# A change to a kernel

A Trainium2 kernel in raw Bass. Each change is traced through the code before it is run; then its result is given, and at the end why.

## The inputs

The reference program's inputs, by name, type and shape:

~~~text
L0_attn_X: float32 [4, 512, 512]
L0_attn_ln_w: float32 [512]
L0_attn_ln_b: float32 [512]
L0_attn_W_in: float32 [512, 1536]
L0_attn_W_out: float32 [512, 512]
L0_ffn_gate_w: float32 [512, 64]
L0_ffn_bias: float32 [64]
L0_ffn_w_gate: float32 [64, 512, 192]
L0_ffn_w_up: float32 [64, 512, 192]
L0_ffn_w_down: float32 [64, 192, 512]
L0_ffn_ws_gate: float32 [512, 192]
L0_ffn_ws_up: float32 [512, 192]
L0_ffn_ws_down: float32 [192, 512]
~~~

## The kernel

This version passes the check below.

~~~python
from contextlib import ExitStack
import concourse.bass as bass
import numpy as np
from concourse import mybir
F32 = mybir.dt.float32
F32R = mybir.dt.float32r
BF16 = mybir.dt.bfloat16
U32 = mybir.dt.uint32
ALU = mybir.AluOpType
ACT = mybir.ActivationFunctionType
AX = mybir.AxisListType.X
D = 512
T = 2048
NT = 16
B = 4
S = 512
NH = 16
DH = 32
E = 64
K = 6
F = 192
FH = 96
CAP = 96
NG = 8
KG = 4
ROW = D + E
EPS = 1e-5
BIG = 3.0e38
SM = float(1.0 / np.sqrt(np.float32(DH)))
C_ID, C_UT, C_LM, C_IE, C_RB, C_TK, C_N = 0, 128, 256, 320, 384, 448, 464
def shape_constants():
    c = np.zeros((128, C_N), np.float32)
    p = np.arange(128)
    c[:, C_ID:C_ID + 128] = np.eye(128)
    c[:, C_UT:C_UT + 128] = p[:, None] < np.arange(128)[None, :]
    g = np.arange(NG)
    c[:, C_LM:C_LM + 64] = (g[None, :] < g[:, None]).astype(np.float32).reshape(1, 64)
    c[:, C_IE:C_IE + 64] = np.arange(E)[None, :]
    c[:, C_RB:C_RB + 64] = E * CAP - CAP * np.arange(E)[None, :]
    c[:, C_TK:C_TK + 16] = T - (np.arange(NT)[None, :] * 128 + p[:, None])
    rot = DH // 2
    inv = (np.float32(1.0) / np.float32(10000.0) ** (np.arange(0, rot, 2, dtype=np.float32) / np.float32(rot))).astype(np.float32)
    ang = np.repeat((np.arange(S, dtype=np.float32)[:, None] * inv[None, :]).astype(np.float32), 2, axis=-1)
    r = np.zeros((DH, 2, S), np.float32)
    r[:, 0, :] = 1.0
    r[:rot, 0, :] = np.cos(ang).T
    r[:rot, 1, :] = np.sin(ang).T * np.where(np.arange(rot) % 2 == 0, -1.0, 1.0)[:, None]
    return c, np.tile(r, (4, 1, 1)).astype(np.float32)
class Queues:
    def __init__(self, nc, ctx):
        self.items = {n: [] for n in ("pe", "act", "dve", "pool", "sp")}
        self.sem = {n: ctx.enter_context(nc.semaphore("done_" + n)) for n in self.items}
        self.count = dict.fromkeys(self.items, 0)
        self.dma_count = {}
        self.dma_last = {}
    def op(self, eng, fn, *waits):
        self.count[eng] += 1
        self.items[eng].append((fn, waits, self.sem[eng], 1))
        return ("done_" + eng, self.sem[eng], self.count[eng])
    def quiet(self, eng, fn, *waits):
        self.items[eng].append((fn, waits, None, 0))
    def dma(self, eng, name, sem, fn, *waits):
        self.dma_count[name] = self.dma_count.get(name, 0) + 16
        self.items[eng].append((fn, waits, sem, 16))
        self.dma_last[name] = (name, sem, self.dma_count[name])
        return self.dma_last[name]
    def wait(self, eng, *waits):
        self.items[eng].append((None, waits, None, 0))
    def all_done(self):
        return [("done_" + n, self.sem[n], v) for n, v in self.count.items() if v] + list(self.dma_last.values())
    def emit(self, eng, e):
        seen = {}
        for fn, waits, sem, by in self.items[eng]:
            for w in waits:
                for name, s, v in (w if isinstance(w, list) else [w]):
                    if seen.get(name, 0) < v:
                        e.wait_ge(s, v)
                        seen[name] = v
            if fn is not None:
                ins = fn(e)
                if sem is not None:
                    ins.then_inc(sem, by)
def macaron_kernel(nc, X_in, ln_w, ln_b, W_in, W_out, gate_w, bias, w_gate, w_up, w_down,
                   ws_gate, ws_up, ws_down, consts, rope, out):
    x_rows = X_in.rearrange("b s d -> (b s) d")
    o_rows = out.rearrange("b s d -> (b s) d")
    with ExitStack() as ctx:
        base = 16 * 1024 + 128
        names = {}
        def at(name, off, shape, dt=F32):
            names[name] = names.get(name, 0) + 1
            return nc.alloc_sbuf_tensor_at(f"{name}_{names[name]}", shape, dt, offset=base + off)
        def sem(name):
            return ctx.enter_context(nc.semaphore(name))
        KB = 1024
        X = at("X", 0, [128, NT, D])
        cst = at("cst", 32 * KB, [128, C_N])
        utb = at("utb", 34 * KB, [128, 128], BF16)
        onb = at("onb", 34 * KB + 256, [128, 128], BF16)
        biasb = at("biasb", 34 * KB + 512, [128, E])
        lnw = at("lnw", 34 * KB + 768, [128, 4])
        lnb = at("lnb", 34 * KB + 800, [128, 4])
        gw = at("gw", 35 * KB, [128, 4, E])
        wsgu = at("wsgu", 36 * KB, [128, 4, 2, F])
        wsd = at("wsd", 42 * KB, [128, 2, D])
        A0 = 46 * KB
        ident = cst[:, C_ID:C_ID + 128]
        ps = [ctx.enter_context(nc.psum_tensor(f"ps{i}", [128, 2, 512], F32)) for i in range(4)]
        def bank(i):
            return ps[i // 2][:, i % 2, :]
        q = Queues(nc, ctx)
        op, dma = q.op, q.dma
        s_x = [sem(f"s_x{g}") for g in range(4)]
        s_c = sem("s_c")
        s_ln = sem("s_ln")
        s_fw = sem("s_fw")
        s_aw = sem("s_aw")
        tx = [dma("sp", f"x{g}", s_x[g], lambda e, g=g: e.dma_start(
            X[:, 4 * g:4 * g + 4, :], x_rows[512 * g:512 * g + 512, :].rearrange("(i p) d -> p i d", p=128)))
            for g in range(4)]
        tc = dma("act", "c", s_c, lambda e: e.dma_start(cst[:, :], consts))
        tc = dma("act", "c", s_c, lambda e: e.dma_start(biasb[:, :], bias.partition_broadcast(128)))
        tc = dma("act", "c", s_c, lambda e: e.dma_start(gw[:, :, :], gate_w.rearrange("(p c) n -> p c n", c=4)))
        tfw = dma("act", "fw", s_fw, lambda e: e.dma_start(wsgu[:, :, 0, :], ws_gate.rearrange("(p c) n -> p c n", c=4)))
        tfw = dma("act", "fw", s_fw, lambda e: e.dma_start(wsgu[:, :, 1, :], ws_up.rearrange("(p c) n -> p c n", c=4)))
        tfw = dma("act", "fw", s_fw, lambda e: e.dma_start(wsd[0:FH, :, :], ws_down.rearrange("(c p) n -> p c n", c=2)))
        tln = dma("act", "ln", s_ln, lambda e: e.dma_start(lnw[:, :], ln_w.rearrange("(p c) -> p c", c=4)))
        tln = dma("act", "ln", s_ln, lambda e: e.dma_start(lnb[:, :], ln_b.rearrange("(p c) -> p c", c=4)))
        op("dve", lambda e: e.tensor_copy(utb[:, :], cst[:, C_UT:C_UT + 128]), tc)
        tcb = op("dve", lambda e: e.memset(onb[:, :], 1.0))
        t_x = [tx[i // 4] for i in range(NT)]
        def rstd(src_var, ve, sq, r, t, wait):
            a = op("dve", lambda e: e.tensor_scalar(ve, src_var, EPS, None, ALU.add), wait)
            b = op("act", lambda e: e.activation(sq, ve, ACT.Sqrt), a)
            c = op("dve", lambda e: e.reciprocal(r, sq), b)
            c = op("dve", lambda e: e.tensor_tensor(t, r, r, ALU.mult), c)
            c = op("dve", lambda e: e.tensor_tensor(t, t, ve, ALU.mult), c)
            c = op("dve", lambda e: e.tensor_scalar(t, t, -0.5, 1.5, ALU.mult, ALU.add), c)
            return op("dve", lambda e: e.tensor_tensor(r, r, t, ALU.mult), c)
        def ffn(n, t_x):
            NR = 7
            ring = [(at("gu", A0 + r * 10 * KB, [128, 4, 2, F]), at("wd", A0 + r * 10 * KB + 6 * KB, [FH, 2, D]))
                    for r in range(NR)]
            A1 = A0 + 70 * KB
            xnT = at("xnT", A1, [128, 4, T])
            XN = at("XN", A1 + 32 * KB, [128, 4, D])
            buf = [at("buf", A1 + j * 2304, [CAP, ROW]) for j in range(4)]
            o = A1 + 4 * 2304
            bufT = [at("bufT", o + j * 1536, [128, 4, CAP]) for j in range(2)]
            sg = [at("sg", o + 3072 + j * 768, [FH, 2, CAP]) for j in range(2)]
            hT = [at("hT", o + 4608 + j * 768, [FH, 2, CAP]) for j in range(2)]
            osb = [at("osb", o + 6144 + j * 2048, [CAP, D]) for j in range(3)]
            A2 = A1 + 40 * KB
            R = [at(f"R{j}", A2 + 4 * KB * j, [128, NT, E]) for j in range(7)]
            G = [at("G", A2 + 12 * KB * j, [128, K, D]) for j in range(2)]
            SELb = at("SELb", A2 + 28 * KB, [128, NT, E], BF16)
            CUMb = at("CUMb", A2 + 30 * KB, [128, NT, E], BF16)
            keyT = at("keyT", A2 + 32 * KB, [128, T // 2])
            sgs = at("sgs", A2 + 36 * KB, [FH, 2, S])
            hTs = at("hTs", A2 + 40 * KB, [FH, 2, S])
            A3 = A2 + 44 * KB
            BS = at("BS", A3, [128, NT, 6])
            MV = at("MV", A3 + 384, [128, NT, 2])
            VE = at("VE", A3 + 512, [128, NT])
            SQ = at("SQ", A3 + 576, [128, NT])
            RS = at("RS", A3 + 640, [128, NT])
            TM = at("TM", A3 + 704, [128, NT])
            V8 = at("V8", A3 + 768, [128, NT, 8])
            I8 = at("I8", A3 + 1280, [128, NT, 8], U32)
            SLOT = at("SLOT", A3 + 1792, [128, NT, 8], U32)
            i6 = at("i6", A3 + 2304, [128, NT])
            den = at("den", A3 + 2368, [128, NT])
            lst = at("lst", A3 + 2432, [128, CAP])
            cand = at("cand", A3 + 2816, [E, 2 * CAP])
            first = at("first", A3 + 3584, [E, CAP])
            tok = at("tok", A3 + 3968, [CAP, E], U32)
            tokf = at("tokf", A3 + 4224, [CAP, E])
            assert A3 + 4480 <= 207 * KB
            xn_d = nc.dram_tensor(f"xn_d{n}", [T, ROW], F32, kind="Internal").ap()
            out_d = nc.dram_tensor(f"out_d{n}", [E * CAP, D], F32, kind="Internal").ap()
            s_ring = [sem(f"s_ring{n}_{r}") for r in range(NR)]
            s_xn = [sem(f"s_xn{n}_{r}") for r in range(4)]
            s_w = sem(f"s_w{n}")
            s_buf = [sem(f"s_buf{n}_{r}") for r in range(4)]
            s_out = [sem(f"s_out{n}_{r}") for r in range(3)]
            s_g = [sem(f"s_g{n}_{r}") for r in range(2)]
            def load(x, *waits):
                gu, wd = ring[x % NR]
                nm, s = f"ring{n}_{x % NR}", s_ring[x % NR]
                dma("sp", nm, s, lambda e: e.dma_start(gu[:, :, 0, :], w_gate[x].rearrange("(p c) f -> p c f", c=4)), *waits)
                dma("sp", nm, s, lambda e: e.dma_start(gu[:, :, 1, :], w_up[x].rearrange("(p c) f -> p c f", c=4)))
                return dma("sp", nm, s, lambda e: e.dma_start(wd[:, :, :], w_down[x].rearrange("(c p) h -> p c h", c=2)))
            t_ring = {x: load(x) for x in range(NR)}
            tb, t_evT, t_lg, t_xnd = {}, {}, {}, {}
            for g in range(4):
                tiles = range(4 * g, 4 * g + 4)
                for i in tiles:
                    tb[i] = op("dve", lambda e, i=i: e.bn_stats(BS[:, i, :], X[:, i, :]), t_x[i])
                for i in tiles:
                    tb[i] = op("dve", lambda e, i=i: e.bn_aggr(MV[:, i, :], BS[:, i, :]), tb[i])
                gs = slice(4 * g, 4 * g + 4)
                tr = rstd(MV[:, gs, 1], VE[:, gs], SQ[:, gs], RS[:, gs], TM[:, gs], tb[4 * g + 3])
                for i in tiles:
                    w = [t_evT[i - 4], t_xnd[i - 4]] if i >= 4 else []
                    tn = op("dve", lambda e, i=i: e.tensor_scalar(XN[:, i % 4, :], X[:, i, :], MV[:, i, 0:1], RS[:, i:i + 1],
                                                                  ALU.subtract, ALU.mult), tr, *w)
                    t_xnd[i] = dma("act", f"xn{n}_{i % 4}", s_xn[i % 4], lambda e, i=i: e.dma_start(
                        xn_d[128 * i:128 * i + 128, 0:D], XN[:, i % 4, :]), tn)
                    w = [t_evT[i - 2]] if i >= 2 else []
                    for c in range(4):
                        tt = op("pe", lambda e, i=i, c=c: e.transpose(bank(i % 2)[:, 128 * c:128 * c + 128], XN[:, i % 4, c:D:4], ident),
                                tn, tc, *w)
                    t_evT[i] = op("act", lambda e, i=i: e.copy(xnT[:, :, 128 * i:128 * i + 128],
                                                               bank(i % 2).rearrange("p (c t) -> p c t", c=4)), tt)
                    for c in range(4):
                        t_lg[i] = op("pe", lambda e, i=i, c=c: e.matmul(
                            bank(2 + i // 8)[:, 64 * (i % 8):64 * (i % 8) + 64],
                            xnT[:, c, 128 * i:128 * i + 128], gw[:, c, :], start=(c == 0), stop=(c == 3)), t_evT[i])
            t_hs, t_up, t_sh, t_dn, t_shc = {}, {}, {}, {}, {}
            def shared_up(gq):
                w = [t_hs[gq - 1]] if gq else []
                for j in range(4):
                    for c in range(4):
                        t_up[gq] = op("pe", lambda e, j=j, c=c: e.matmul(
                            bank(4 + j)[0:FH, :], wsgu[:, c, j // 2, FH * (j % 2):FH * (j % 2) + FH],
                            xnT[:, c, S * gq:S * gq + S], start=(c == 0), stop=(c == 3)), tfw, t_evT[4 * gq + 3], *w)
            def shared_act(gq):
                w = [t_hs[gq - 1]] if gq else []
                a = op("act", lambda e: e.activation(sgs[:, :, :], ps[2][0:FH, :, :], ACT.Silu), t_up[gq], *w)
                w = [t_dn[gq - 1]] if gq else []
                t_hs[gq] = op("dve", lambda e: e.tensor_tensor(hTs[:, :, :], sgs[:, :, :], ps[3][0:FH, :, :], ALU.mult), a, *w)
            def shared_down(gq):
                for j in range(4):
                    i = 4 * gq + j
                    w = [t_shc[i - 2]] if i >= 2 else [t_evT[NT - 1]]
                    for h in range(2):
                        t_dn[gq] = op("pe", lambda e, j=j, i=i, h=h: e.matmul(
                            bank(i % 2), hTs[:, h, 128 * j:128 * j + 128], wsd[0:FH, h, :],
                            start=(h == 0), stop=(h == 1)), t_hs[gq], *w)
                    w = [t_sh[i - 4]] if i >= 4 else [t_xnd[NT - 4 + i]]
                    t_shc[i] = op("act", lambda e, i=i: e.activation(XN[:, i % 4, :], bank(i % 2), ACT.Copy, scale=0.5), t_dn[gq], *w)
                    t_sh[i] = op("pool", lambda e, i=i: e.tensor_tensor(X[:, i, :], X[:, i, :], XN[:, i % 4, :], ALU.add), t_shc[i])
            SC, SB, P1, P2, SEL, W, P3 = [r[:, :, :] for r in R]
            flat = lambda ap: ap.rearrange("p i e -> p (i e)")
            grp = lambda ap: ap.rearrange("p i (g j) -> p (i g) j", j=8)
            bE = lambda ap: ap.unsqueeze(2).to_broadcast([128, NT, E])
            cE = lambda o: cst[:, o:o + 64].unsqueeze(1).to_broadcast([128, NT, E])
            dv = lambda fn, *w: op("dve", fn, *w)
            TT = lambda o, a, b, f: (lambda e: e.tensor_tensor(o, a, b, f))
            shared_up(0)
            t_sc = op("act", lambda e: e.activation(SC.rearrange("p (a i) e -> p a (i e)", a=2), ps[1][:, :, :], ACT.Sigmoid), t_lg[NT - 1])
            shared_act(0)
            shared_up(1)
            shared_down(0)
            t = dv(TT(SB, SC, biasb[:, :].unsqueeze(1).to_broadcast([128, NT, E]), ALU.add), t_sc, tc)
            s8 = grp(SB)
            part = lambda ap, o, m, j: flat(ap)[:, o:o + m * j].rearrange("p (m j) -> p m j", j=j)
            h1, l1 = part(P1, 0, 128, 4), part(P1, 512, 128, 4)
            h2, l2, u2 = part(P2, 0, 128, 2), part(P2, 256, 128, 2), part(P2, 512, 128, 2)
            h3, l3, u3, gsum, rank, msk, neg = (flat(P3)[:, 128 * j:128 * j + 128] for j in range(7))
            dv(TT(h1, s8[:, :, 0::2], s8[:, :, 1::2], ALU.max), t)
            t = dv(TT(l1, s8[:, :, 0::2], s8[:, :, 1::2], ALU.min), t)
            dv(TT(h2, h1[:, :, 0::2], h1[:, :, 1::2], ALU.max), t)
            dv(TT(l2, h1[:, :, 0::2], h1[:, :, 1::2], ALU.min), t)
            t = dv(TT(u2, l1[:, :, 0::2], l1[:, :, 1::2], ALU.max), t)
            t = dv(TT(l2, l2, u2, ALU.max), t)
            dv(TT(h3, h2[:, :, 0], h2[:, :, 1], ALU.max), t)
            dv(TT(l3, h2[:, :, 0], h2[:, :, 1], ALU.min), t)
            t = dv(TT(u3, l2[:, :, 0], l2[:, :, 1], ALU.max), t)
            t = dv(TT(l3, l3, u3, ALU.max), t)
            t = dv(TT(gsum, h3, l3, ALU.add), t)
            G3 = gsum.rearrange("p (i g) -> p i g", g=NG)
            ga = G3.unsqueeze(2).to_broadcast([128, NT, NG, NG])
            gb = G3.unsqueeze(3).to_broadcast([128, NT, NG, NG])
            r4 = lambda ap: ap.rearrange("p i (g j) -> p i g j", j=NG)
            dv(TT(r4(P1), ga, gb, ALU.is_gt), t)
            t = dv(TT(r4(P2), ga, gb, ALU.is_equal), t)
            t = dv(TT(P2, P2, cE(C_LM), ALU.mult), t)
            t = dv(TT(P1, P1, P2, ALU.add), t)
            t = dv(lambda e: e.tensor_reduce(rank, grp(P1), AX, ALU.add), t)
            t = dv(lambda e: e.tensor_scalar(msk, rank, float(KG), None, ALU.is_lt), t)
            t = dv(lambda e: e.tensor_scalar(neg, msk, BIG, -BIG, ALU.mult, ALU.add), t)
            bg = lambda ap: ap.unsqueeze(2).to_broadcast([128, 128, 8])
            t = dv(TT(grp(P1), s8, bg(msk), ALU.mult), t)
            t = dv(TT(grp(P1), grp(P1), bg(neg), ALU.add), t)
            shared_act(1)
            for i in range(NT):
                tv = dv(lambda e, i=i: e.max(V8[:, i, :], P1[:, i, :]), t)
            for i in range(NT):
                ti = dv(lambda e, i=i: e.max_index(I8[:, i, :], V8[:, i, :], P1[:, i, :]), tv)
            t = dv(lambda e: e.tensor_copy(i6[:, :], I8[:, :, K - 1]), ti)
            dv(TT(P2, cE(C_IE), bE(i6[:, :]), ALU.is_le), t)
            t = dv(TT(SEL, P1, bE(V8[:, :, K - 1]), ALU.is_equal), t)
            t3 = dv(TT(P3, P1, bE(V8[:, :, K - 1]), ALU.is_gt), t)
            t = dv(TT(P2, P2, SEL, ALU.mult), t)
            t_sel = dv(TT(SEL, P2, P3, ALU.add), t, t3)
            t_key = dv(TT(flat(P1).rearrange("p (i a e) -> p a i e", a=2, e=E), SEL.rearrange("p (a i) e -> p a i e", a=2),
                          cst[:, C_TK:C_TK + 16].rearrange("p (a i) -> p a i", a=2).unsqueeze(3).to_broadcast([128, 2, 8, E]),
                          ALU.mult), t_sel)
            for i in range(8):
                tp = op("pe", lambda e, i=i: e.transpose(bank(2 + i // 4)[:, 128 * (i % 4):128 * (i % 4) + 128],
                                                         flat(P1)[:, 128 * i:128 * i + 128], ident), t_key, t_sc)
            shared_up(2)
            shared_down(1)
            t = dv(TT(P2, SC, SEL, ALU.mult), t_sel)
            t = dv(lambda e: e.tensor_reduce(den[:, :], P2, AX, ALU.add), t)
            t = dv(lambda e: e.reciprocal(den[:, :], den[:, :]), t)
            t = dv(lambda e: e.scalar_tensor_tensor(out=W, in0=P2, scalar=1.25, in1=bE(den[:, :]), op0=ALU.mult, op1=ALU.mult), t)
            t_wd = dma("act", f"w{n}", s_w, lambda e: e.dma_start(xn_d[:, D:ROW].rearrange("(i p) e -> p i e", p=128), W), t)
            t_kT = dv(lambda e: e.tensor_copy(keyT[:, :].rearrange("p (a b) -> p a b", a=2), ps[1][:, :, :]), tp)
            shared_act(2)
            t = t_kT
            for r in range(CAP // 8):
                t = dv(lambda e, r=r: e.max(lst[:, 8 * r:8 * r + 8], keyT[:, :]), t)
                if r < CAP // 8 - 1:
                    t = dv(lambda e, r=r: e.match_replace(keyT[:, :], lst[:, 8 * r:8 * r + 8], keyT[:, :], 0.0), t)
                if r == 5:
                    shared_up(3)
                    shared_down(2)
                    shared_act(3)
            dv(lambda e: e.tensor_copy(cand[:, 0:CAP], lst[0:E, :]), t)
            t = dv(lambda e: e.tensor_copy(cand[:, CAP:2 * CAP], lst[E:128, :]), t)
            for r in range(CAP // 8):
                t = dv(lambda e, r=r: e.max(first[:, 8 * r:8 * r + 8], cand[:, :]), t)
                if r < CAP // 8 - 1:
                    t = dv(lambda e, r=r: e.match_replace(cand[:, :], first[:, 8 * r:8 * r + 8], cand[:, :], 0.0), t)
            tp = op("pe", lambda e: e.transpose(bank(2)[0:CAP, 0:E], first[:, :], cst[0:E, C_ID:C_ID + E]), t, t_kT)
            t = dv(lambda e: e.tensor_scalar(tokf[:, :], bank(2)[0:CAP, 0:E], -1.0, float(T), ALU.mult, ALU.add), tp)
            t_tok = dv(lambda e: e.tensor_scalar(tok[:, :], tokf[:, :], float(T - 1), None, ALU.min), t)
            shared_down(3)
            t_sb = dv(lambda e: e.tensor_copy(SELb[:, :, :], SEL), t_sel)
            t = dv(lambda e: e.memset(CUMb[:, 0, :], 0.0))
            for i in range(1, NT):
                t = dv(lambda e, i=i: e.tensor_tensor(CUMb[:, i, :], CUMb[:, i - 1, :], SELb[:, i - 1, :], ALU.add), t, t_sb)
            fb = lambda ap, h: ap[:, 8 * h:8 * h + 8, :].rearrange("p i e -> p (i e)")
            for h in range(2):
                op("pe", lambda e, h=h: e.matmul(bank(2 + h), utb[:, :], fb(SELb, h), start=True, stop=False), t, t_tok, tcb)
                tp = op("pe", lambda e, h=h: e.matmul(bank(2 + h), onb[:, :], fb(CUMb, h), start=False, stop=True), t)
            pos = ps[1][:, :, :].rearrange("p a (i e) -> p (a i) e", e=E)
            t = dv(TT(P1, cE(C_RB), pos, ALU.subtract), tp)
            t2 = dv(lambda e: e.scalar_tensor_tensor(out=flat(P2).rearrange("p (a n) -> p a n", a=2), in0=ps[1][:, :, :], scalar=float(CAP),
                                                     in1=flat(SEL).rearrange("p (a n) -> p a n", a=2), op0=ALU.is_lt, op1=ALU.mult), tp)
            t_pos = t2
            t = dv(TT(P1, P1, P2, ALU.mult), t2)
            for i in range(NT):
                tv = dv(lambda e, i=i: e.max(V8[:, i, :], P1[:, i, :]), t)
            t_slot = dv(lambda e: e.tensor_scalar(SLOT[:, :, :], V8[:, :, :], -1.0, float(E * CAP), ALU.mult, ALU.add), tv)
            t_buf, t_bT, t_gu, t_h, t_d, t_ev, t_out = {}, {}, {}, {}, {}, {}, {}
            def gather(x):
                w = [t_ev[x - 4]] if x >= 4 else [t_tok, t_wd, t_up[3]] + [t_xnd[i] for i in range(NT - 4, NT)]
                t_buf[x] = dma("pool", f"buf{n}_{x % 4}", s_buf[x % 4], lambda e: e.indirect_dma_start(
                    out=buf[x % 4][:, :], out_offset=None, in_=xn_d, in_offset=bass.IndirectOffsetOnAxis(ap=tok[:, x:x + 1], axis=0),
                    bounds_check=T - 1, oob_is_err=False), *w)
            for x in range(4):
                gather(x)
            for st in range(E + 2):
                x = st
                if x < E:
                    w = [t_bT[x - 2]] if x >= 2 else [t_shc[NT - 1]]
                    for c in range(4):
                        tt = op("pe", lambda e, x=x, c=c: e.transpose(bank(x % 2)[:, CAP * c:CAP * c + CAP],
                                                                      buf[x % 4][:, c:D:4], cst[0:CAP, C_ID:C_ID + CAP]), t_buf[x], *w)
                    w = [t_gu[x - 2]] if x >= 2 else []
                    t_bT[x] = op("act", lambda e, x=x: e.copy(bufT[x % 2][:, :, :], bank(x % 2)[:, 0:4 * CAP].rearrange("p (c t) -> p c t", c=4)), tt, *w)
                x = st - 1
                if 0 <= x < E:
                    gu, wd = ring[x % NR]
                    w = [t_h[x - 2]] if x >= 2 else [t_pos]
                    for j in range(4):
                        for c in range(4):
                            t_gu[x] = op("pe", lambda e, x=x, gu=gu, j=j, c=c: e.matmul(
                                bank(2 + x % 2)[0:FH, CAP * j:CAP * j + CAP], gu[:, c, j // 2, FH * (j % 2):FH * (j % 2) + FH],
                                bufT[x % 2][:, c, :], start=(c == 0), stop=(c == 3)), t_bT[x], t_ring[x], *w)
                    w = [t_h[x - 2]] if x >= 2 else []
                    a = op("act", lambda e, x=x: e.activation(sg[x % 2][:, :, :].rearrange("p a b -> p (a b)"),
                                                              bank(2 + x % 2)[0:FH, 0:2 * CAP], ACT.Silu), t_gu[x], *w)
                    w = [t_d[x - 2]] if x >= 2 else []
                    t_h[x] = op("dve", lambda e, x=x: e.tensor_tensor(
                        hT[x % 2][:, :, :].rearrange("p a b -> p (a b)"), sg[x % 2][:, :, :].rearrange("p a b -> p (a b)"),
                        bank(2 + x % 2)[0:FH, 2 * CAP:4 * CAP], ALU.mult), a, *w)
                x = st - 2
                if 0 <= x < E:
                    gu, wd = ring[x % NR]
                    w = [t_ev[x - 2]] if x >= 2 else [t_hs[3]]
                    for h in range(2):
                        t_d[x] = op("pe", lambda e, x=x, wd=wd, h=h: e.matmul(bank(4 + x % 2)[0:CAP, :], hT[x % 2][:, h, :], wd[:, h, :],
                                                                            start=(h == 0), stop=(h == 1)), t_h[x], *w)
                    w = [t_out[x - 3]] if x >= 3 else []
                    t_ev[x] = op("dve", lambda e, x=x: e.tensor_scalar(osb[x % 3][:, :], bank(4 + x % 2)[0:CAP, :],
                                                                       buf[x % 4][:, D + x:D + x + 1], None, ALU.mult), t_d[x], *w)
                    t_out[x] = dma("sp", f"out{n}_{x % 3}", s_out[x % 3], lambda e, x=x: e.dma_start(
                        out_d[CAP * x:CAP * x + CAP, :], osb[x % 3][:, :]), t_ev[x])
                    if x + NR < E:
                        t_ring[x + NR] = load(x + NR, t_d[x])
                    if x + 4 < E:
                        gather(x + 4)
            t_cx = {}
            for i in range(NT):
                g = G[i % 2]
                w = [t_cx[i - 2]] if i >= 2 else [t_slot]
                tm = op("dve", lambda e, g=g: e.memset(g[:, :, :], 0.0), *w)
                for k in range(K):
                    tg = dma("pool", f"g{n}_{i % 2}", s_g[i % 2], lambda e, g=g, i=i, k=k: e.indirect_dma_start(
                        out=g[:, k, :], out_offset=None, in_=out_d, in_offset=bass.IndirectOffsetOnAxis(ap=SLOT[:, i, k:k + 1], axis=0),
                        bounds_check=E * CAP - 1, oob_is_err=False), tm, *[t_out[x] for x in range(E - 3, E)])
                t = op("dve", lambda e, g=g: e.tensor_tensor(g[:, 0::2, :], g[:, 0::2, :], g[:, 1::2, :], ALU.add), tg)
                t = op("dve", lambda e, g=g: e.tensor_tensor(g[:, 0, :], g[:, 0, :], g[:, 2, :], ALU.add), t)
                t = op("dve", lambda e, g=g: e.tensor_tensor(g[:, 0, :], g[:, 0, :], g[:, 4, :], ALU.add), t)
                t_cx[i] = op("dve", lambda e, g=g, i=i: e.tensor_tensor(X[:, i, :], X[:, i, :], g[:, 0, :], ALU.add), t, t_sh[i])
            return [t_cx[i] for i in range(NT)]
        def phase():
            done = q.all_done()
            for n in q.items:
                q.wait(n, done)
        def attention(t_x):
            win = at("win", A0, [128, 4, 3 * D])
            wout = at("wout", A0 + 24 * KB, [128, 4, D])
            rp = at("rp", A0 + 32 * KB, [128, 2, S])
            xT = at("xT", A0 + 36 * KB, [128, 4, S])
            Z = at("Z", A0 + 44 * KB, [128, 2, D])
            ZH = at("ZH", A0 + 48 * KB, [128, 2, D])
            V = at("V", A0 + 52 * KB, [128, 4, NH, 64])
            HI = at("HI", A0 + 68 * KB, [128, 4, S], F32R)
            LO = at("LO", A0 + 76 * KB, [128, 4, S], F32R)
            Qs = at("Qs", A0 + 84 * KB, [98, 8, S], F32R)
            Ks = at("Ks", A0 + 100 * KB, [98, 8, S], F32R)
            PT = [at("PT", A0 + 116 * KB + 4 * KB * j, [128, 2, S]) for j in range(4)]
            cT = at("cT", A0 + 132 * KB, [128, 4, S])
            t1 = at("t1", A0 + 140 * KB, [128, 2, S])
            t2 = at("t2", A0 + 144 * KB, [128, 2, S])
            RD = at("RD", A0 + 148 * KB, [128, 2, S])
            Mx = at("Mx", A0 + 152 * KB, [128, 4, 8])
            mh = at("mh", A0 + 153 * KB, [8, 2, S], F32R)
            BS = at("BS", A0 + 157 * KB, [128, 4, 6])
            MV = at("MV", A0 + 157 * KB + 96, [128, 4, 2])
            sc4 = [at("sc4", A0 + 157 * KB + 128 + 32 * j, [128, 4]) for j in range(4)]
            s_st = sem("s_st")
            s_m = sem("s_m")
            taw = dma("sp", "aw", s_aw, lambda e: e.dma_start(win[:, :, :], W_in.rearrange("(p c) n -> p c n", c=4)))
            taw = dma("sp", "aw", s_aw, lambda e: e.dma_start(wout[:, :, :], W_out.rearrange("(c p) n -> p c n", c=4)))
            taw = dma("sp", "aw", s_aw, lambda e: e.dma_start(rp[:, :, :], rope))
            op("dve", lambda e: e.memset(V[:, :, :, 32:64], 1.0))
            t_one = op("dve", lambda e: e.memset(Ks[96:98, :, :].bitcast(F32), 1.0))
            mx = [None]
            st = {"ring01": [None, None], "xT": [], "V": [], "hilo": None, "stack": None, "t1": [None, None], "pt": [None] * 4,
                  "ctx": [None, None], "cT": [], "S": [None, None], "m": None, "Z": [None, None], "zh": [None, None], "mx": None}
            turn = [0]
            def take():
                j = turn[0] % 2
                turn[0] += 1
                return j, ([st["ring01"][j]] if st["ring01"][j] else [])
            w_ = lambda *xs: [x for x in xs if x]
            t_xo = {}
            def prepare(b):
                tb = {}
                VE, SQ, RS, TM = [a[:, :] for a in sc4]
                tr = None
                for j in range(4):
                    tb[j] = op("dve", lambda e, j=j: e.bn_stats(BS[:, j, :], X[:, 4 * b + j, :]), t_x[4 * b + j], *w_(st["mx"]))
                for j in range(4):
                    tb[j] = op("dve", lambda e, j=j: e.bn_aggr(MV[:, j, :], BS[:, j, :]), tb[j])
                tr = rstd(MV[:, :, 1], VE, SQ, RS, TM, tb[3])
                for j in range(4):
                    i = 4 * b + j
                    tz = op("dve", lambda e, i=i, j=j: e.tensor_scalar(Z[:, j % 2, :], X[:, i, :], MV[:, j, 0:1], RS[:, j:j + 1],
                                                                       ALU.subtract, ALU.mult), tr, *w_(st["Z"][j % 2]))
                    t_xo[i] = op("pool", lambda e, i=i, j=j: e.tensor_tensor(X[:, i, :], X[:, i, :], Z[:, j % 2, :], ALU.add), tz)
                    t = op("dve", lambda e, j=j: e.bn_stats(BS[:, j, :], Z[:, j % 2, :]), tz)
                    t = op("dve", lambda e, j=j: e.bn_aggr(MV[:, j, :], BS[:, j, :]), t)
                    t = rstd(MV[:, j:j + 1, 1], VE[:, j:j + 1], SQ[:, j:j + 1], RS[:, j:j + 1], TM[:, j:j + 1], t)
                    th = op("dve", lambda e, j=j: e.tensor_scalar(ZH[:, j % 2, :], Z[:, j % 2, :], MV[:, j, 0:1], RS[:, j:j + 1],
                                                                  ALU.subtract, ALU.mult), t, *w_(st["zh"][j % 2]))
                    st["mx"] = th
                    st["Z"][j % 2] = [th, t_xo[i]]
                    bk, w = take()
                    for c in range(4):
                        tt = op("pe", lambda e, j=j, c=c, bk=bk: e.transpose(bank(bk)[:, 128 * c:128 * c + 128], ZH[:, j % 2, c:D:4], ident), th, *w)
                    st["zh"][j % 2] = tt
                    for c in range(4):
                        te = op("act", lambda e, j=j, c=c, bk=bk: e.activation(
                            xT[:, c, 128 * j:128 * j + 128], bank(bk)[:, 128 * c:128 * c + 128], ACT.Identity,
                            bias=lnb[:, c:c + 1], scale=lnw[:, c:c + 1]), tt, tln, *st["xT"])
                    st["ring01"][bk] = te
                st["xTr"] = te
                rd = []
                for j in range(4):
                    bk, w = take()
                    for c in range(4):
                        tt = op("pe", lambda e, j=j, c=c, bk=bk: e.matmul(bank(bk), xT[:, c, 128 * j:128 * j + 128], win[:, c, 2 * D:3 * D],
                                                                          start=(c == 0), stop=(c == 3)), te, taw, *w)
                    tv = op("act", lambda e, j=j, bk=bk: e.copy(V[:, j, :, 0:32], bank(bk).rearrange("p (h d) -> p h d", d=DH)), tt, *st["V"])
                    st["ring01"][bk] = tv
                st["Vr"] = tv
            def project(b, hf):
                for ch in range(4):
                    col = D * (ch // 2) + 256 * hf + 128 * (ch % 2)
                    bk, w = take()
                    for c in range(4):
                        tp = op("pe", lambda e, c=c, bk=bk, col=col: e.matmul(bank(bk), win[:, c, col:col + 128], xT[:, c, :],
                                                                            start=(c == 0), stop=(c == 3)), st["xTr"], taw, *w)
                    y = ch % 2
                    w = w_(st["t1"][y])
                    a = op("dve", lambda e, bk=bk, y=y: e.stream_shuffle(t2[:, y, :], bank(bk), [i ^ 1 for i in range(32)]), tp, *w)
                    a = op("pool", lambda e, y=y: e.tensor_tensor(t2[:, y, :], t2[:, y, :], rp[:, 1, :], ALU.mult), a, taw)
                    d = op("dve", lambda e, bk=bk, y=y: e.tensor_tensor(t1[:, y, :], bank(bk), rp[:, 0, :], ALU.mult), tp, taw, *w)
                    st["ring01"][bk] = d
                    d = op("pool", lambda e, y=y: e.tensor_tensor(t1[:, y, :], t1[:, y, :], t2[:, y, :], ALU.add), d, a)
                    h = op("act", lambda e, y=y, ch=ch: e.copy(HI[:, ch, :], t1[:, y, :]), d, *w_(st["stack"]))
                    l = op("dve", lambda e, y=y, ch=ch: e.tensor_tensor(LO[:, ch, :], t1[:, y, :], HI[:, ch, :].bitcast(F32), ALU.subtract),
                           h, *w_(st["stack"]))
                    st["t1"][y] = l
                if hf == 1:
                    st["xT"] = [tp]
                st["hilo"] = l
            def stack():
                for dst, ch, parts in ((Qs, 0, (HI, HI, LO)), (Ks, 2, (HI, LO, HI))):
                    for s_, src in enumerate(parts):
                        for j in range(4):
                            t = dma("sp", "st", s_st, lambda e, dst=dst, ch=ch, s_=s_, src=src, j=j: e.dma_start(
                                dst[32 * s_:32 * s_ + 32, j::4, :].bitcast(F32), src[32 * j:32 * j + 32, ch:ch + 2, :].bitcast(F32)), st["hilo"], *w_(*st["S"]))
                st["stack"] = t
            def maxima():
                tm = {}
                for hl in range(8):
                    for p2 in range(2):
                        bk = 1 + (2 * hl + p2) % 2
                        for y in range(2):
                            qt = 2 * p2 + y
                            t = op("pe", lambda e, bk=bk, y=y, hl=hl, qt=qt: e.matmul(
                                ps[bk][:, y, :], Qs[0:96, hl, 128 * qt:128 * qt + 128], Ks[0:96, hl, :], start=True, stop=True),
                                st["stack"], *w_(st["S"][bk - 1]))
                        st["S"][bk - 1] = op("dve", lambda e, bk=bk, hl=hl, p2=p2: e.tensor_reduce(
                            Mx[:, 2 * p2:2 * p2 + 2, hl], ps[bk][:, :, :], AX, ALU.max, negate=True), t, *w_(st["m"]))
                return st["S"][1]
            def rows(tm):
                bk, w = take()
                for qt in range(4):
                    t = op("pe", lambda e, qt=qt, bk=bk: e.transpose(bank(bk)[0:8, 128 * qt:128 * qt + 128], Mx[:, qt, :], ident), tm, *w)
                st["m"] = t
                a = op("act", lambda e, bk=bk: e.copy(mh[:, 0, :], bank(bk)[0:8, :]), t, *w_(st.get("md")))
                d = op("dve", lambda e, bk=bk: e.tensor_tensor(mh[:, 1, :], bank(bk)[0:8, :], mh[:, 0, :].bitcast(F32), ALU.subtract), a)
                st["ring01"][bk] = d
                for j in range(2):
                    st["md"] = dma("act", "m", s_m, lambda e, j=j: e.dma_start(Qs[96 + j:97 + j, :, :].bitcast(F32), mh[:, j, :].bitcast(F32)), d)
            def heads(b, hf):
                for pr in range(4):
                    ck = pr % 2
                    cb = bank(6 + ck)
                    for p2 in range(2):
                        for hh in range(2):
                            hl = 2 * pr + hh
                            bk = 1 + hh
                            for y in range(2):
                                kt = 2 * p2 + y
                                t = op("pe", lambda e, bk=bk, y=y, hl=hl, kt=kt: e.matmul(
                                    ps[bk][:, y, :], Ks[0:98, hl, 128 * kt:128 * kt + 128], Qs[0:98, hl, :], start=True, stop=True),
                                    st["stack"], st["md"], t_one, *w_(st["S"][bk - 1]))
                            z = 2 * p2 + hh
                            st["S"][bk - 1] = op("act", lambda e, bk=bk, z=z: e.activation(
                                PT[z][:, :, :], ps[bk][:, :, :], ACT.Exp, scale=SM), t, *w_(st["pt"][z]))
                    for kt in range(4):
                        for hh in range(2):
                            z = 2 * (kt // 2) + hh
                            h = 8 * hf + 2 * pr + hh
                            t = op("pe", lambda e, kt=kt, hh=hh, z=z, h=h, cb=cb: e.matmul(
                                cb[64 * hh:64 * hh + 64, :], V[:, kt, h, :], PT[z][:, kt % 2, :],
                                start=(kt == 0), stop=(kt == 3), skip_group_check=True),
                                st["S"][0], st["S"][1], st["Vr"], *(st["ctx"][ck] or []))
                    for z in range(4):
                        st["pt"][z] = t
                    r = op("dve", lambda e, ck=ck, cb=cb: e.reciprocal(RD[:, ck, :], cb), t)
                    done = []
                    for hh in range(2):
                        h = 8 * hf + 2 * pr + hh
                        done.append(op("dve", lambda e, ck=ck, cb=cb, hh=hh, h=h: e.tensor_tensor(
                            cT[32 * (h % 4):32 * (h % 4) + 32, h // 4, :], cb[64 * hh:64 * hh + 32, :],
                            RD[64 * hh + 32:64 * hh + 64, ck, :], ALU.mult), r, *st["cT"]))
                    st["ctx"][ck] = done
                if hf == 1:
                    st["V"] = [t]
                    st["cT"] = []
                st["cTr"] = done
            def result(b):
                for j in range(4):
                    i = 4 * b + j
                    bk, w = take()
                    for c in range(4):
                        t = op("pe", lambda e, j=j, c=c, bk=bk: e.matmul(bank(bk), cT[:, c, 128 * j:128 * j + 128], wout[:, c, :],
                                                                        start=(c == 0), stop=(c == 3)), *st["cTr"], taw, *w)
                    t_xo[i] = op("dve", lambda e, i=i, bk=bk: e.tensor_tensor(X[:, i, :], X[:, i, :], bank(bk), ALU.add), t, t_xo[i])
                    st["ring01"][bk] = t_xo[i]
                st["cT"] = [t]
            steps = [(b, hf) for b in range(B) for hf in range(2)]
            prepare(0)
            project(0, 0)
            stack()
            for n, (b, hf) in enumerate(steps):
                tm = maxima()
                rows(tm)
                if n + 1 < len(steps):
                    nb, nh = steps[n + 1]
                    if nh == 1:
                        project(nb, 1)
                heads(b, hf)
                if n + 1 < len(steps):
                    nb, nh = steps[n + 1]
                    if nh == 0:
                        prepare(nb)
                        project(nb, 0)
                    stack()
                if hf == 1:
                    result(b)
            return [t_xo[i] for i in range(NT)]
        t_x = ffn(0, t_x)
        phase()
        t_x = attention(t_x)
        phase()
        t_x = ffn(1, t_x)
        s_o = sem("s_o")
        for i in range(NT):
            to = dma("sp", "o", s_o, lambda e, i=i: e.dma_start(o_rows[128 * i:128 * i + 128, :], X[:, i, :]), t_x[i])
        q.wait("sp", to)
        block = ctx.enter_context(nc.Block())
        block.sync(lambda e: q.emit("sp", e))
        block.scalar(lambda e: q.emit("act", e))
        block.vector(lambda e: q.emit("dve", e))
        block.gpsimd(lambda e: q.emit("pool", e))
        block.tensor(lambda e: q.emit("pe", e))
_INS = ["L0_attn_X", "L0_attn_ln_w", "L0_attn_ln_b", "L0_attn_W_in", "L0_attn_W_out", "L0_ffn_gate_w", "L0_ffn_bias",
        "L0_ffn_w_gate", "L0_ffn_w_up", "L0_ffn_w_down", "L0_ffn_ws_gate", "L0_ffn_ws_up", "L0_ffn_ws_down"]
def kernel(**inputs):
    import concourse.bacc as bacc
    from concourse.bass_utils import run_bass_kernel_spmd
    nc = bacc.Bacc("TRN2", target_bir_lowering=False, num_devices=1)
    given = {n: np.ascontiguousarray(inputs[n]) for n in _INS}
    given["consts"], given["rope"] = shape_constants()
    arrays, args = {}, []
    for n, a in given.items():
        arrays["in_" + n] = a
        args.append(nc.dram_tensor("in_" + n, a.shape, mybir.dt.from_np(a.dtype), kind="ExternalInput").ap())
    args.append(nc.dram_tensor("out_0", (B, S, D), F32, kind="ExternalOutput").ap())
    macaron_kernel(nc, *args)
    r = run_bass_kernel_spmd(nc, [arrays], core_ids=[0])
    return r.results[0]["out_0"]
~~~

## The check

Each version is built for the chip and then run in the instruction-level simulator with its race detector on. The run must end, and the outputs must be finite and agree with the reference within bounds. A version can fail by a data race, a semaphore race, a deadlock, NaN or inf, wrong values, a read of memory that it has not written, or a refusal by the build. The simulator fills memory that was never written with NaN and refuses most reads of bytes that still belong to an earlier tile.

## Change 1, to the kernel above

~~~diff
--- before.py
+++ after.py
@@ -36,7 +36,6 @@
     g = np.arange(NG)
     c[:, C_LM:C_LM + 64] = (g[None, :] < g[:, None]).astype(np.float32).reshape(1, 64)
     c[:, C_IE:C_IE + 64] = np.arange(E)[None, :]
-    c[:, C_RB:C_RB + 64] = E * CAP - CAP * np.arange(E)[None, :]
     c[:, C_TK:C_TK + 16] = T - (np.arange(NT)[None, :] * 128 + p[:, None])
     rot = DH // 2
     inv = (np.float32(1.0) / np.float32(10000.0) ** (np.arange(0, rot, 2, dtype=np.float32) / np.float32(rot))).astype(np.float32)
@@ -137,7 +136,7 @@
             c = op("dve", lambda e: e.tensor_tensor(t, t, ve, ALU.mult), c)
             c = op("dve", lambda e: e.tensor_scalar(t, t, -0.5, 1.5, ALU.mult, ALU.add), c)
             return op("dve", lambda e: e.tensor_tensor(r, r, t, ALU.mult), c)
-        def ffn(n, t_x):
+        def ffn(n, t_x, y):
             NR = 7
             ring = [(at("gu", A0 + r * 10 * KB, [128, 4, 2, F]), at("wd", A0 + r * 10 * KB + 6 * KB, [FH, 2, D]))
                     for r in range(NR)]
@@ -152,9 +151,6 @@
             osb = [at("osb", o + 6144 + j * 2048, [CAP, D]) for j in range(3)]
             A2 = A1 + 40 * KB
             R = [at(f"R{j}", A2 + 4 * KB * j, [128, NT, E]) for j in range(7)]
-            G = [at("G", A2 + 12 * KB * j, [128, K, D]) for j in range(2)]
-            SELb = at("SELb", A2 + 28 * KB, [128, NT, E], BF16)
-            CUMb = at("CUMb", A2 + 30 * KB, [128, NT, E], BF16)
             keyT = at("keyT", A2 + 32 * KB, [128, T // 2])
             sgs = at("sgs", A2 + 36 * KB, [FH, 2, S])
             hTs = at("hTs", A2 + 40 * KB, [FH, 2, S])
@@ -167,7 +163,6 @@
             TM = at("TM", A3 + 704, [128, NT])
             V8 = at("V8", A3 + 768, [128, NT, 8])
             I8 = at("I8", A3 + 1280, [128, NT, 8], U32)
-            SLOT = at("SLOT", A3 + 1792, [128, NT, 8], U32)
             i6 = at("i6", A3 + 2304, [128, NT])
             den = at("den", A3 + 2368, [128, NT])
             lst = at("lst", A3 + 2432, [128, CAP])
@@ -177,13 +172,12 @@
             tokf = at("tokf", A3 + 4224, [CAP, E])
             assert A3 + 4480 <= 207 * KB
             xn_d = nc.dram_tensor(f"xn_d{n}", [T, ROW], F32, kind="Internal").ap()
-            out_d = nc.dram_tensor(f"out_d{n}", [E * CAP, D], F32, kind="Internal").ap()
             s_ring = [sem(f"s_ring{n}_{r}") for r in range(NR)]
             s_xn = [sem(f"s_xn{n}_{r}") for r in range(4)]
             s_w = sem(f"s_w{n}")
             s_buf = [sem(f"s_buf{n}_{r}") for r in range(4)]
-            s_out = [sem(f"s_out{n}_{r}") for r in range(3)]
-            s_g = [sem(f"s_g{n}_{r}") for r in range(2)]
+            s_out = sem(f"s_out{n}")
+            s_y = sem(f"s_y{n}")
             def load(x, *waits):
                 gu, wd = ring[x % NR]
                 nm, s = f"ring{n}_{x % NR}", s_ring[x % NR]
@@ -216,7 +210,7 @@
                         t_lg[i] = op("pe", lambda e, i=i, c=c: e.matmul(
                             bank(2 + i // 8)[:, 64 * (i % 8):64 * (i % 8) + 64],
                             xnT[:, c, 128 * i:128 * i + 128], gw[:, c, :], start=(c == 0), stop=(c == 3)), t_evT[i])
-            t_hs, t_up, t_sh, t_dn, t_shc = {}, {}, {}, {}, {}
+            t_hs, t_up, t_sh, t_dn, t_shc, w_out = {}, {}, {}, {}, {}, []
             def shared_up(gq):
                 w = [t_hs[gq - 1]] if gq else []
                 for j in range(4):
@@ -240,6 +234,7 @@
                     w = [t_sh[i - 4]] if i >= 4 else [t_xnd[NT - 4 + i]]
                     t_shc[i] = op("act", lambda e, i=i: e.activation(XN[:, i % 4, :], bank(i % 2), ACT.Copy, scale=0.5), t_dn[gq], *w)
                     t_sh[i] = op("pool", lambda e, i=i: e.tensor_tensor(X[:, i, :], X[:, i, :], XN[:, i % 4, :], ALU.add), t_shc[i])
+                w_out.append(dma("act", f"y{n}", s_y, lambda e, i=i: e.dma_start(y[128 * i:128 * i + 128, :], X[:, i, :]), t_sh[i]))
             SC, SB, P1, P2, SEL, W, P3 = [r[:, :, :] for r in R]
             flat = lambda ap: ap.rearrange("p i e -> p (i e)")
             grp = lambda ap: ap.rearrange("p i (g j) -> p (i g) j", j=8)
@@ -294,9 +289,9 @@
             t3 = dv(TT(P3, P1, bE(V8[:, :, K - 1]), ALU.is_gt), t)
             t = dv(TT(P2, P2, SEL, ALU.mult), t)
             t_sel = dv(TT(SEL, P2, P3, ALU.add), t, t3)
-            t_key = dv(TT(flat(P1).rearrange("p (i a e) -> p a i e", a=2, e=E), SEL.rearrange("p (a i) e -> p a i e", a=2),
-                          cst[:, C_TK:C_TK + 16].rearrange("p (a i) -> p a i", a=2).unsqueeze(3).to_broadcast([128, 2, 8, E]),
-                          ALU.mult), t_sel)
+            t_key = dv(lambda e: e.scalar_tensor_tensor(
+                out=P1, in0=SEL, scalar=float(T), in1=cst[:, C_TK:C_TK + 16].unsqueeze(2).to_broadcast([128, NT, E]),
+                op0=ALU.mult, op1=ALU.add), t_sel)
             for i in range(8):
                 tp = op("pe", lambda e, i=i: e.transpose(bank(2 + i // 4)[:, 128 * (i % 4):128 * (i % 4) + 128],
                                                          flat(P1)[:, 128 * i:128 * i + 128], ident), t_key, t_sc)
@@ -325,32 +320,16 @@
                 if r < CAP // 8 - 1:
                     t = dv(lambda e, r=r: e.match_replace(cand[:, :], first[:, 8 * r:8 * r + 8], cand[:, :], 0.0), t)
             tp = op("pe", lambda e: e.transpose(bank(2)[0:CAP, 0:E], first[:, :], cst[0:E, C_ID:C_ID + E]), t, t_kT)
-            t = dv(lambda e: e.tensor_scalar(tokf[:, :], bank(2)[0:CAP, 0:E], -1.0, float(T), ALU.mult, ALU.add), tp)
-            t_tok = dv(lambda e: e.tensor_scalar(tok[:, :], tokf[:, :], float(T - 1), None, ALU.min), t)
+            t = dv(lambda e: e.tensor_scalar(tokf[:, :], bank(2)[0:CAP, 0:E], float(T), float(T), ALU.is_gt, ALU.mult), tp)
+            t_tok = dv(lambda e: e.scalar_tensor_tensor(out=tok[:, :], in0=tokf[:, :], scalar=float(T), in1=bank(2)[0:CAP, 0:E],
+                                                        op0=ALU.add, op1=ALU.subtract), t)
             shared_down(3)
-            t_sb = dv(lambda e: e.tensor_copy(SELb[:, :, :], SEL), t_sel)
-            t = dv(lambda e: e.memset(CUMb[:, 0, :], 0.0))
-            for i in range(1, NT):
-                t = dv(lambda e, i=i: e.tensor_tensor(CUMb[:, i, :], CUMb[:, i - 1, :], SELb[:, i - 1, :], ALU.add), t, t_sb)
-            fb = lambda ap, h: ap[:, 8 * h:8 * h + 8, :].rearrange("p i e -> p (i e)")
-            for h in range(2):
-                op("pe", lambda e, h=h: e.matmul(bank(2 + h), utb[:, :], fb(SELb, h), start=True, stop=False), t, t_tok, tcb)
-                tp = op("pe", lambda e, h=h: e.matmul(bank(2 + h), onb[:, :], fb(CUMb, h), start=False, stop=True), t)
-            pos = ps[1][:, :, :].rearrange("p a (i e) -> p (a i) e", e=E)
-            t = dv(TT(P1, cE(C_RB), pos, ALU.subtract), tp)
-            t2 = dv(lambda e: e.scalar_tensor_tensor(out=flat(P2).rearrange("p (a n) -> p a n", a=2), in0=ps[1][:, :, :], scalar=float(CAP),
-                                                     in1=flat(SEL).rearrange("p (a n) -> p a n", a=2), op0=ALU.is_lt, op1=ALU.mult), tp)
-            t_pos = t2
-            t = dv(TT(P1, P1, P2, ALU.mult), t2)
-            for i in range(NT):
-                tv = dv(lambda e, i=i: e.max(V8[:, i, :], P1[:, i, :]), t)
-            t_slot = dv(lambda e: e.tensor_scalar(SLOT[:, :, :], V8[:, :, :], -1.0, float(E * CAP), ALU.mult, ALU.add), tv)
             t_buf, t_bT, t_gu, t_h, t_d, t_ev, t_out = {}, {}, {}, {}, {}, {}, {}
             def gather(x):
                 w = [t_ev[x - 4]] if x >= 4 else [t_tok, t_wd, t_up[3]] + [t_xnd[i] for i in range(NT - 4, NT)]
                 t_buf[x] = dma("pool", f"buf{n}_{x % 4}", s_buf[x % 4], lambda e: e.indirect_dma_start(
                     out=buf[x % 4][:, :], out_offset=None, in_=xn_d, in_offset=bass.IndirectOffsetOnAxis(ap=tok[:, x:x + 1], axis=0),
-                    bounds_check=T - 1, oob_is_err=False), *w)
+                    bounds_check=T - 1, oob_is_err=True), *w)
             for x in range(4):
                 gather(x)
             for st in range(E + 2):
@@ -365,7 +344,7 @@
                 x = st - 1
                 if 0 <= x < E:
                     gu, wd = ring[x % NR]
-                    w = [t_h[x - 2]] if x >= 2 else [t_pos]
+                    w = [t_h[x - 2]] if x >= 2 else []
                     for j in range(4):
                         for c in range(4):
                             t_gu[x] = op("pe", lambda e, x=x, gu=gu, j=j, c=c: e.matmul(
@@ -388,26 +367,14 @@
                     w = [t_out[x - 3]] if x >= 3 else []
                     t_ev[x] = op("dve", lambda e, x=x: e.tensor_scalar(osb[x % 3][:, :], bank(4 + x % 2)[0:CAP, :],
                                                                        buf[x % 4][:, D + x:D + x + 1], None, ALU.mult), t_d[x], *w)
-                    t_out[x] = dma("sp", f"out{n}_{x % 3}", s_out[x % 3], lambda e, x=x: e.dma_start(
-                        out_d[CAP * x:CAP * x + CAP, :], osb[x % 3][:, :]), t_ev[x])
+                    t_out[x] = dma("pool", f"out{n}", s_out, lambda e, x=x: e.indirect_dma_start(
+                        out=y, out_offset=bass.IndirectOffsetOnAxis(ap=tok[:, x:x + 1], axis=0), in_=osb[x % 3][:, :], in_offset=None,
+                        bounds_check=T - 1, oob_is_err=True, compute_op=ALU.add), t_ev[x], *(w_out[-1:] if x == 0 else [t_out[x - 1]]))
                     if x + NR < E:
                         t_ring[x + NR] = load(x + NR, t_d[x])
                     if x + 4 < E:
                         gather(x + 4)
-            t_cx = {}
-            for i in range(NT):
-                g = G[i % 2]
-                w = [t_cx[i - 2]] if i >= 2 else [t_slot]
-                tm = op("dve", lambda e, g=g: e.memset(g[:, :, :], 0.0), *w)
-                for k in range(K):
-                    tg = dma("pool", f"g{n}_{i % 2}", s_g[i % 2], lambda e, g=g, i=i, k=k: e.indirect_dma_start(
-                        out=g[:, k, :], out_offset=None, in_=out_d, in_offset=bass.IndirectOffsetOnAxis(ap=SLOT[:, i, k:k + 1], axis=0),
-                        bounds_check=E * CAP - 1, oob_is_err=False), tm, *[t_out[x] for x in range(E - 3, E)])
-                t = op("dve", lambda e, g=g: e.tensor_tensor(g[:, 0::2, :], g[:, 0::2, :], g[:, 1::2, :], ALU.add), tg)
-                t = op("dve", lambda e, g=g: e.tensor_tensor(g[:, 0, :], g[:, 0, :], g[:, 2, :], ALU.add), t)
-                t = op("dve", lambda e, g=g: e.tensor_tensor(g[:, 0, :], g[:, 0, :], g[:, 4, :], ALU.add), t)
-                t_cx[i] = op("dve", lambda e, g=g, i=i: e.tensor_tensor(X[:, i, :], X[:, i, :], g[:, 0, :], ALU.add), t, t_sh[i])
-            return [t_cx[i] for i in range(NT)]
+            return t_out[E - 1]
         def phase():
             done = q.all_done()
             for n in q.items:
@@ -611,15 +578,16 @@
                 if hf == 1:
                     result(b)
             return [t_xo[i] for i in range(NT)]
-        t_x = ffn(0, t_x)
+        y_d = nc.dram_tensor("y_d", [T, D], F32, kind="Internal").ap()
+        t_y = ffn(0, t_x, y_d)
         phase()
-        t_x = attention(t_x)
+        s_y = [sem(f"s_yx{g}") for g in range(4)]
+        t_x = [dma("sp", f"yx{g}", s_y[g], lambda e, g=g: e.dma_start(
+            X[:, 4 * g:4 * g + 4, :], y_d[512 * g:512 * g + 512, :].rearrange("(i p) d -> p i d", p=128)), t_y) for g in range(4)]
+        t_x = attention([t_x[i // 4] for i in range(NT)])
         phase()
-        t_x = ffn(1, t_x)
-        s_o = sem("s_o")
-        for i in range(NT):
-            to = dma("sp", "o", s_o, lambda e, i=i: e.dma_start(o_rows[128 * i:128 * i + 128, :], X[:, i, :]), t_x[i])
-        q.wait("sp", to)
+        t_y = ffn(1, t_x, o_rows)
+        q.wait("pool", t_y)
         block = ctx.enter_context(nc.Block())
         block.sync(lambda e: q.emit("sp", e))
         block.scalar(lambda e: q.emit("act", e))
~~~

### Trace

1. Hunks, in order.
- `shape_constants` loses the `C_RB` columns, so those 64 columns stay zero.
- `ffn` gains the argument `y`.
- `G`, `SELb`, `CUMb`, `SLOT`, `out_d` and the rings `s_out`, `s_g` go. One `s_out` and one `s_y` come in.
- `w_out` is a new list, filled in `shared_down` by a DMA from `X` to `y` on the act queue.
- `t_key` becomes `SEL * T + (T - token)`, written to `P1` in its natural layout.
- `tokf`/`tok` decode that key from bank 2.
- The position block (`SELb`, `CUMb`, `t_pos`, `t_slot`) goes.
- The gather has `oob_is_err=True`.
- The first expert matmuls lose the wait on `t_pos`.
- `t_out[x]` becomes an indirect scatter to `y` with `compute_op=ALU.add` on the pool queue.
- The combine loop goes, and `ffn` returns `t_out[E - 1]`.
- The caller makes `y_d`, reloads `X` from it, and ends with a wait on pool.

2. Removed constant and buffers. Does any remaining line read `C_RB`, `SLOT`, `SELb`, `CUMb` or `G`? `cE(C_RB)` was in the removed block, and the printed code has no other reader. `utb` and `onb` are still written but no longer read, which is harmless.

3. Key encoding. `out=P1, in0=SEL, scalar=float(T)` with `C_TK` holding `T - token` gives, for a chosen token, 4096 - token, between 2049 and 4096. An unchosen token gives 2048 - token, between 1 and 2048. All are integers below 2^24, exact in fp32, as the Trainium skill states for VectorE's fp32 arithmetic. Chosen keys therefore sort above unchosen ones, and earlier tokens above later ones.

4. Layout. The old `P1` view interleaved tile i with tile i+8. Now `flat(P1)[:, 128*i:128*i+128]` holds tiles 2i and 2i+1. After the transposes, partitions 0-63 of `keyT` hold the even tiles and 64-127 the odd ones, each with 1024 tokens. Does the merge depend on which tiles share a partition? `cand` takes 96 from each half and `first` takes the largest 96 of 192, so any split works. All keys are at least 1, so the 0.0 put in by `match_replace` never comes back among 96 of 1024 or 96 of 192.

5. Decode. `tokf = (key > T) * T`, then `tok = (tokf + T) - key`. For key 4096 it is 4096 - 4096 = 0. For key 2049 it is 2047. For unchosen key 2048 it is 0, for key 1 it is 2047. All lie in 0..2047, so `oob_is_err=True` finds nothing to refuse. The second instruction has `in0` in SBUF and `in1` in PSUM, one tensor input from PSUM, which is the limit the Trainium skill's PSUM page gives. Its wait is `t`, the write of `tokf`, itself after `tp`.

6. Duplicate rows. An indirect scatter-add needs unique indices within one DMA. The 96 keys of one expert are distinct tokens, because padding is made of unchosen tokens, each with its own index. Padding adds zero, since `W = P2 * ...` with `P2 = SC * SEL` is 0 there. Uniqueness holds.

7. Removed wait `t_pos`. Expert 0 writes bank 2 and expert 1 bank 3. Is an earlier reader still active? The last read of bank 2 is the `tok` instruction, whose token is `t_tok`. `gather(0)` waits on `t_tok`, the PE transposes wait on `t_buf[0]`, and `t_gu[0]` waits on `t_bT[0]`. Bank 3 was last read by `t_kT`, which precedes the `lst` chain and `t_tok`. Both are ordered.

8. Scatter chain. For x=0 the waits are `t_ev[0]` and `w_out[-1:]`; for x=1, `t_ev[1]` and `t_out[0]`; for x=63, `t_ev[63]` and `t_out[62]`. With `s_out` the totals are 16, 32, ..., 1024, each accumulate starting after the previous has fully landed, so two accumulates never overlap on a row. `osb[x % 3]` is rewritten after `t_out[x - 3]`. The add is issued from pool, where accumulation is allowed.

9. The seed of `y`. The accumulate reads its destination first, so each of the 2048 rows of `y` must have been written. The writer is
`w_out.append(dma("act", f"y{n}", s_y, lambda e, i=i: e.dma_start(y[128 * i:128 * i + 128, :], X[:, i, :]), t_sh[i]))`.
Where does it stand? The line before it, `t_sh[i] = op("pool", ...)`, is indented 20 columns, in `for j in range(4):`. The new line is indented 16 columns, level with the `for`. It thus runs once per call, after the loop, with `i` left at `4 * gq + 3`.

10. By hand: `shared_down(0)` visits i = 0, 1, 2, 3, then writes y rows 384..511 from `X[:, 3, :]`. `shared_down(1)` writes rows 896..1023 (i=7), `shared_down(2)` rows 1408..1535 (i=11), `shared_down(3)` rows 1920..2047 (i=15). The slice covers 128 rows, not 512. Rows 0..383, 512..895, 1024..1407 and 1536..1919 get no plain write: 1536 of 2048.

11. Does another line fill them? `y_d` is made by `nc.dram_tensor("y_d", [T, D], F32, kind="Internal")` just before `ffn(0, t_x, y_d)`. The printed code holds only two kinds of writes to it: the four DMAs above and the scatter-adds. `X` still holds tiles 0, 1, 2 but nothing carries them to `y`. So the gap is real.

12. First contact: `t_out[0]` waits on `w_out[-1:]`, whose value is 64 on `s_y`, so four DMAs have landed. It then accumulates into the 96 rows that `tok[:, 0]` names. Tokens of expert 0 are taken from the lowest upward, and with padding from token 0 up; rows among 0..383 are named unless the routing is extreme. Later experts name further rows. The accumulate reads bytes of `y_d` that were never written, which the simulator fills with NaN.

13. Even with no expert naming some row, the reload `X[:, 4*g:4*g+4, :]` from `y_d[512*g:...]` reads all 512 rows. `bn_stats` in `prepare(0)` would take them. The read of unwritten memory is certain on every schedule.

14. Remaining places. The reload waits on `t_y` on sp and follows `phase()`, so it is ordered behind all scatters. The final `q.wait("pool", t_y)` covers the last scatter. Semaphore names `s_y0`, `s_y1`, `s_yx0`..`s_yx3` are distinct. The wait 64 on `s_y` is the full total, so shared increments do not blur it.

15. Weighing: the arithmetic, the ordering and the bank reuse close. The seed of `y` does not: 12 of 16 tiles are never copied, and the first scatter-add reads unwritten DRAM. NaN in the values is the same fault met a moment later, so the forecast is a read of never-written memory, with NaN as the nearest other label.

Verdict before the run: it reads memory that it has not written, or goes out of bounds (chance of passing: 3 in 100).

### Result

The version produced NaN or inf.

~~~text
NonfiniteError: y_d has 196608 nan elements, 75%
~~~

## Trying a fix

Steps 9 to 13 found this. The message's 196608 elements are 384 rows of 512, the unwritten rows 0 to 383; 75% is their share of the 512 rows that the first reload of `y_d` reads. Indenting the seed DMA covers every tile and keeps its token.

~~~diff
--- before.py
+++ after.py
@@ -235,5 +235,5 @@
                     t_shc[i] = op("act", lambda e, i=i: e.activation(XN[:, i % 4, :], bank(i % 2), ACT.Copy, scale=0.5), t_dn[gq], *w)
                     t_sh[i] = op("pool", lambda e, i=i: e.tensor_tensor(X[:, i, :], X[:, i, :], XN[:, i % 4, :], ALU.add), t_shc[i])
-                w_out.append(dma("act", f"y{n}", s_y, lambda e, i=i: e.dma_start(y[128 * i:128 * i + 128, :], X[:, i, :]), t_sh[i]))
+                    w_out.append(dma("act", f"y{n}", s_y, lambda e, i=i: e.dma_start(y[128 * i:128 * i + 128, :], X[:, i, :]), t_sh[i]))
             SC, SB, P1, P2, SEL, W, P3 = [r[:, :, :] for r in R]
             flat = lambda ap: ap.rearrange("p i e -> p (i e)")
~~~

Sixteen DMAs per call now seed all 2048 rows, and `w_out[-1:]` carries 256, the full total of `s_y`, before the first scatter-add. The act queue waits on pool after each tile, but that pool add needs only an earlier act copy, so no cycle forms. `phase()` holds the reload until every copy of `X` has landed. The rest of the change has not yet been tested by values, so a fault hidden behind the NaN is the main risk. Chance of passing: 90 in 100.

The patched version passed the check.

The run confirms that a plain copy of every tile cures the fault; the patched version was not run on a chip. "The unwritten rows 0 to 383" and "the first reload" are likely, since the reload with `g` = 0 is issued first, but the message does not show them: each of the four reloads has 384 unwritten rows, and it names no `g`. The act queue now waits on pool at every tile instead of once a call. One 512-row DMA after the loop should also do (not run).

## Why change 1 failed

An accumulate reads its destination and writes it later, as the DMA page of the Trainium skill says, so each row must be written first. Adding to NaN cannot remove it. Before the change nothing was seeded: `X` stayed in SBUF, the combine added into it there, and the last loop stored all sixteen tiles. A chip would be harmed (not run): twelve tiles would build on whatever DRAM held, and `out_0` is seeded the same way.

The trace in hindsight. Steps 9 and 10 decided it: the indentation of the append and the rows that follow from it.

Step 15 is false only in the label it draws: "so the forecast is a read of never-written memory". NaN in `y_d` is what was reported. The element count fits a 512-row reload, which is step 13's access, so the report likely came there rather than at the 96-row scatter of step 12, which does run earlier. That agrees with step 15's "met a moment later". Step 12's claim about which rows expert 0 names rests on the routing, a guess.

The patched version's pass agrees, in the simulator, with the trace on the key decode, the index bounds and the removed `t_pos` wait. No run tested any of these alone.

To carry over. When a change makes DMA accumulation build on a buffer seeded by plain copies, list the rows each seed copy writes, checking its loop level and the index value it captures, and compare the union with the rows that the accumulates and the later reads touch, here the whole buffer.
